# Macaron block with software-pipelined softmax FFN and linear attention: PSUM layout of the FFN output projection and its two readers

A Trainium2 kernel in raw Bass, reviewed for correctness before it was run.

## The reference

~~~python
import numpy as np
import jax
import jax.numpy as jnp
def _softmax(x, axis=-1):
    return jax.nn.softmax(x, axis=axis)
def _gelu(x):
    return jax.nn.gelu(x, approximate=True)
def _silu(x):
    return jax.nn.silu(x)
def _sigmoid(x):
    return jax.nn.sigmoid(x)
def _layernorm(x, axis=-1, eps=1e-05):
    m = jnp.mean(x, axis=axis, keepdims=True)
    v = jnp.var(x, axis=axis, keepdims=True)
    return (x - m) / jnp.sqrt(v + eps)
def _scatter_add(tgt, idx, src, axis=0):
    return tgt.at[idx].add(src)
def _segment_sum(src, seg, n):
    return jax.ops.segment_sum(src, seg, n)
kernel_name = 'mk_macaron_d1_jaxref_r4_939477'
def setup_inputs(seed: int=0):
    np.random.seed(seed)
    _w = jnp.asarray
    def _L0_attn_setup():
        import jax, jax.numpy as jnp
        import numpy as np
        B, N, D, H = (2, 512, 256, 8)
        DH = D // H
        key = jax.random.key(seed)
        k0, k1, k2 = jax.random.split(key, 3)
        s = 1.0 / np.sqrt(D).astype(np.float32)
        return {'x': jax.random.normal(k0, (B, N, D), dtype=jnp.float32), 'w_qkv': jax.random.normal(k1, (3 * D, D), dtype=jnp.float32) * s, 'b_qkv': jnp.zeros((3 * D,), dtype=jnp.float32), 'w_o': jax.random.normal(k2, (D, D), dtype=jnp.float32) * s, 'b_o': jnp.zeros((D,), dtype=jnp.float32)}
    _L0_attn_in = _L0_attn_setup()
    def _L0_ffn_setup():
        import jax, jax.numpy as jnp
        import numpy as np
        from functools import partial
        HEADS = 16
        EPS = 1e-12
        def _l2_normalize(z):
            n = jnp.linalg.norm(z, axis=-1, keepdims=True)
            return z / jnp.maximum(n, EPS)
        key = jax.random.key(seed)
        kx, kq, kk, kv, ko, kf = jax.random.split(key, 6)
        B, S, D, L = (2, 512, 256, 256)
        scale = 0.02
        return {'x': jax.random.normal(kx, (B, S, D), dtype=jnp.float32), 'Wq': jax.random.normal(kq, (D, L), dtype=jnp.float32) * scale, 'Wk': jax.random.normal(kk, (D, L), dtype=jnp.float32) * scale, 'Wv': jax.random.normal(kv, (D, L), dtype=jnp.float32) * scale, 'Wo': jax.random.normal(ko, (L, D), dtype=jnp.float32) * scale, 'Wff': jax.random.normal(kf, (D, D), dtype=jnp.float32) * scale}
    _L0_ffn_in = _L0_ffn_setup()
    _d = {'L0_attn_x': _L0_attn_in['x'], 'L0_attn_w_qkv': _L0_attn_in['w_qkv'], 'L0_attn_b_qkv': _L0_attn_in['b_qkv'], 'L0_attn_w_o': _L0_attn_in['w_o'], 'L0_attn_b_o': _L0_attn_in['b_o'], 'L0_ffn_Wq': _L0_ffn_in['Wq'], 'L0_ffn_Wk': _L0_ffn_in['Wk'], 'L0_ffn_Wv': _L0_ffn_in['Wv'], 'L0_ffn_Wo': _L0_ffn_in['Wo'], 'L0_ffn_Wff': _L0_ffn_in['Wff']}
    _x0 = _d['L0_attn_x']
    _d['L0_attn_x'] = jax.random.normal(jax.random.fold_in(jax.random.key(seed), 1), (8, 1024, 256), dtype=_x0.dtype)
    del _x0
    return _d
def reference(L0_attn_x, L0_attn_w_qkv, L0_attn_b_qkv, L0_attn_w_o, L0_attn_b_o, L0_ffn_Wq, L0_ffn_Wk, L0_ffn_Wv, L0_ffn_Wo, L0_ffn_Wff):
    def _L0_attn_ref(x, w_qkv, b_qkv, w_o, b_o):
        import jax, jax.numpy as jnp
        import numpy as np
        B, N, D, H = (2, 512, 256, 8)
        DH = D // H
        b, n, d = x.shape
        h = H
        dh = d // h
        qkv = x @ w_qkv.T + b_qkv
        qkv = qkv.reshape(b, n, 3, dh, h)
        qkv = jnp.transpose(qkv, (2, 0, 4, 1, 3))
        q, k, v = (qkv[0], qkv[1], qkv[2])
        attn = jnp.einsum('bhik,bhjk->bhij', q, k)
        out = jnp.einsum('bhik,bhkj->bhij', attn, v)
        out = jnp.transpose(out, (0, 2, 1, 3)).reshape(b, n, d)
        return out @ w_o.T + b_o
    def _L0_ffn_ref(x, Wq, Wk, Wv, Wo, Wff):
        import jax, jax.numpy as jnp
        import numpy as np
        from functools import partial
        HEADS = 16
        EPS = 1e-12
        def _l2_normalize(z):
            n = jnp.linalg.norm(z, axis=-1, keepdims=True)
            return z / jnp.maximum(n, EPS)
        B, S, D = x.shape
        H = HEADS
        L = Wq.shape[1]
        dh = L // H
        def split_heads(t):
            return t.reshape(B, S, H, dh).transpose(0, 2, 1, 3).reshape(B * H, S, dh)
        q = split_heads(x @ Wq)
        k = split_heads(x @ Wk)
        v = split_heads(x @ Wv)
        scores = jnp.einsum('bqd,bkd->bkq', q, k) / jnp.sqrt(jnp.asarray(D, x.dtype))
        attn = jax.nn.softmax(scores, axis=-1)
        out = jnp.einsum('bkq,bkv->bqv', attn, v)
        z = out.reshape(B, H, S, dh).transpose(0, 2, 1, 3).reshape(B, S, L)
        z = z @ Wo
        z = _l2_normalize(z)
        z = z @ Wff
        z = _l2_normalize(z)
        z = jax.nn.gelu(z, approximate=False)
        return z
    x = L0_attn_x
    x = x + 0.5 * _L0_ffn_ref(_layernorm(x, axis=-1), L0_ffn_Wq, L0_ffn_Wk, L0_ffn_Wv, L0_ffn_Wo, L0_ffn_Wff)
    x = x + _L0_attn_ref(_layernorm(x, axis=-1), L0_attn_w_qkv, L0_attn_b_qkv, L0_attn_w_o, L0_attn_b_o)
    x = x + 0.5 * _L0_ffn_ref(_layernorm(x, axis=-1), L0_ffn_Wq, L0_ffn_Wk, L0_ffn_Wv, L0_ffn_Wo, L0_ffn_Wff)
    return x
_drawn_inputs = setup_inputs
def setup_inputs(seed=0):
    import zlib
    import numpy as np
    out = dict(_drawn_inputs(seed))
    spreads = {'L0_attn_b_qkv': (0.0, 0.1), 'L0_attn_b_o': (0.0, 0.8)}
    factors = {'L0_ffn_Wq': 8.0, 'L0_ffn_Wk': 8.0}
    for name, (base, spread) in spreads.items():
        noise = np.random.default_rng([zlib.crc32(name.encode()), seed]).standard_normal(out[name].shape)
        drawn = base * np.exp(spread * noise) if base else spread * noise
        out[name] = jnp.asarray(drawn.astype(out[name].dtype))
    for name, factor in factors.items():
        out[name] = (out[name] * factor).astype(out[name].dtype)
    return out
~~~

## The kernel before

This version failed with a data race:

~~~text
PsumBankConflict: PSUM bank conflict (core 0): DVE READ(ring) and the earlier Activation READ(ring) both use PSUM bank 4, partitions 0-31, and nothing orders them: the earlier instruction is Activation instruction #21 and engine DVE is only synchronized with Activation instructions through #18. Two engines may not access one 2048-byte PSUM bank within the same 32-partition quadrant at the same time, reads included and whether or not their bytes overlap (here partitions 0-127 on Activation and 0-127 on DVE): the bank is one single-ported RAM per partition and the hardware does not arbitrate. On trn2 the NEFF runs to completion and NRT reports TRAINIUM_NC_ERROR_TYPE_PSUM_COLLISION (NRT_EXEC_COMPLETED_WITH_ERR, code 1004), a colliding read can return corrupted data and a colliding Activation or DVE write is mostly dropped; measured for every pairing of a PE write, an Activation read or write and a DVE read or write in one block, clean across quadrants and across banks. Order the two with a semaphore wait, or put them on different banks. (neuron-cc's scheduler fences such pairs, in a pass concourse does not run; Tile serializes the accesses to each PSUM bank.)
Prior Instruction I-1459 : ACT Activation wait:S[filled_u]>=R[Activation_tmp_1456] out=[dt.float32@squares_set:[[256, 128], [1, 256]], dt.float32@sumsq_u_set:[[8, 128], [1, 1]]] in=[dt.float32@ring_set+2048:[[3072, 128], [1, 256]], 0, 1, 0] func=ActivationFunctionType.Square  update:S[u_act]++1
[cut]
~~~

~~~python
import concourse.bass as bass
from concourse import mybir
from contextlib import ExitStack
def build_macaron(nc, x_in, w_qkv, b_qkv, w_o, b_o, Wq, Wk, Wv, Wo, Wff, out):
    f32, bf16 = mybir.dt.float32, mybir.dt.bfloat16
    ALU, ACT, AX = mybir.AluOpType, mybir.ActivationFunctionType, mybir.AxisListType
    B, N, D = x_in.shape
    P = 128
    DC = D // P
    NT = N // P
    BANK = 512
    NB = N // BANK
    FH, FD = 16, D // 16
    AH = 8
    QUARTERS = 4
    HQ = FH // QUARTERS
    TILES = FH * NT
    GROUPS = TILES // HQ
    QT = TILES // QUARTERS
    QG = GROUPS // QUARTERS
    HALVES = 2
    EG = 3
    NM = 8
    SLOTS = 3
    PHASES = 2 * B
    LINEAR = B + 1
    LN_EPS, NORM_EPS2 = 1e-5, 1e-24
    SCORE_SCALE = float(D) ** -0.5
    TERMS = [(0, 0), (0, 1), (1, 0), (1, 1), (0, 2), (2, 0), (1, 2), (2, 1)]
    STACK = 16 * len(TERMS) * HQ
    assert len(TERMS) * FD == P
    xs = nc.dram_tensor("x_slots", (3 * B, N, D), f32, kind="Internal").ap()
    def tokens(rows):
        return rows.rearrange("(t p) d -> p t d", p=P)
    def phase_steps(tiles, prep, post, linear):
        at = {}
        def put(tile, *step):
            at.setdefault(tile, []).append(step)
        if post:
            for t in range(NT):
                put(2 + 3 * t, "u", t)
            put(26, "u_floor")
            put(26, "u_norm")
            put(29, "w_floor")
            put(29, "w_norm")
            put(33, "gelu")
            for k in range(2):
                put(35 + 2 * k, "x1", k)
            if linear:
                for t in range(NT):
                    put(37 + t, "ln2_stats", t)
                put(46, "ln2_aggr")
                put(47, "ln2_rstd")
                for t in range(NT):
                    put(50 + t, "xn2", t)
                put(60, "gram", 0)
                put(64, "gram", 1)
                put(67, "xt2", 0)
                put(70, "T")
                put(73, "xt2", 1)
                put(77, "VK")
                put(84, "G")
                put(91, "H")
                for k in range(4):
                    put(94 + k, "xbias", k)
                for k in range(4):
                    put(100 + 3 * k, "y", k)
        if prep:
            for t in range(NT):
                put(6 + 2 * t, "ln_stats", t)
            put(22, "ln_aggr")
            put(23, "ln_rstd")
            for t in range(NT):
                put(26 + t, "xn", t)
            for dh in range(DC):
                put(36 + 3 * dh, "xt", dh)
            for i in range(4):
                put(42 + 3 * i, "qk", i)
            for k in range(4):
                put(54 + 3 * k, "v", k)
            for i in range(4, 8):
                put(112 + 3 * (i - 4), "qk", i)
        if not tiles:
            order = []
            for t in sorted(at):
                order += at[t]
            if prep:
                order.sort(key=lambda s: s[0] == "v")
            return order
        order = [("v_swap",)]
        for t in range(TILES):
            order += at.get(t, [])
            order.append(("tile", t))
            if t % HQ == 1 and t > HQ:
                order.append(("recip", t // HQ - 1))
            if t % HQ == 1 and t >= 2 * HQ:
                order.append(("av", t // HQ - 2, 0))
            if t % HQ == 3 and t >= 2 * HQ:
                order.append(("av", t // HQ - 2, 1))
            if t == TILES // 2 + 12:
                order.append(("z", 0))
        order.append(("recip", GROUPS - 1))
        for g in (GROUPS - 2, GROUPS - 1):
            for n in range(NB):
                order.append(("av", g, n))
        order.append(("z", 1))
        return order
    PSUM_STEPS = {"tile", "u", "gram", "xt2", "T", "VK", "G", "H", "y", "xt", "qk", "v"}
    PER = {"tile": TILES, "u": NT, "gram": DC, "xt2": DC, "T": 1, "VK": 1, "G": 1, "H": 1, "y": 4,
           "xt": DC, "qk": 8, "v": 4}
    prologue = phase_steps(False, True, False, False)
    linear_body = phase_steps(True, True, True, True)
    plain_body = phase_steps(True, True, True, False)
    epilogue = phase_steps(False, False, True, False)
    ctx = ExitStack()
    with ctx:
        def sb(name, shape, dt=f32):
            return ctx.enter_context(nc.sbuf_tensor(name, shape, dt))
        def sem(name):
            return ctx.enter_context(nc.semaphore(name))
        wqkv = sb("ffn_wqkv", [P, DC, 3 * D])
        wow = sb("ffn_wo_wowff", [P, DC, 2 * D])
        wkv = sb("attn_wkv", [P, DC, 2 * D])
        wqn = sb("attn_wq_rows", [P, DC, D])
        wop = sb("attn_wo_cols", [P, DC, D])
        brow = sb("attn_bkv_row", [1, 2 * D])
        nbrow = sb("attn_nbv_row", [1, 2 * D])
        bqc = sb("attn_bq_col", [P, DC])
        bqb = sb("attn_bq_wide", [P, DC, P])
        bob = sb("attn_bo_wide", [P, D])
        ident = sb("identity", [P, P])
        mask = sb("head_mask", [P, AH])
        half_neg = sb("minus_half", [P, NT])
        zero = sb("zero", [P, 1])
        E = sb("exp_ring", [P, EG * HQ, N])
        stack = [sb(f"kq_stack{i}", [P, 2, HQ, N], bf16) for i in range(2)]
        parts = [sb(f"kq_parts{h}", [P, 6, N], bf16) for h in range(HALVES)]
        qstage = sb("kq_stage", [P, 2, BANK])
        resid = sb("kq_rest", [P, BANK])
        vnext = sb("v_next", [P, NT, D])
        vcur = sb("v_now", [P, NT, D])
        vsc = [sb(f"v_scaled{a}", [P, EG, HQ, 2 * FD]) for a in range(2)]
        negmax = sb("neg_max", [P, NM])
        sums = sb("exp_sums", [P, EG, HQ])
        rsum = sb("exp_rsums", [P, EG, HQ])
        zT = sb("o_T", [P, HALVES, N])
        xp = sb("x_prep", [P, NT, D])
        xr = sb("x_post", [P, NT, D])
        XT = sb("xn_T", [P, DC, N])
        XT2 = xp[:].rearrange("p (c t) d -> p c (t d)", c=DC)
        wb = sb("w_xn2", [P, NT, D + 1])
        junk = sb("squares", [P, D])
        stats = sb("bn_stats", [P, NT, 6])
        mv = sb("bn_mv", [P, NT, 2])
        rstd = sb("rstd", [P, NT])
        stats2 = sb("bn_stats2", [P, NT, 6])
        mv2 = sb("bn_mv2", [P, NT, 2])
        rstd2 = sb("rstd2", [P, NT])
        ssu = sb("sumsq_u", [P, NT])
        ssw = sb("sumsq_w", [P, NT])
        unorm = sb("u_rnorm", [P, NT])
        sink = sb("wait_sink", [P, 1])
        gsc = sb("gelu_scale", [P, NT])
        S = sb("gram_then_vk", [P, DC, D + 1])
        VK = S
        T = sb("t_then_g", [P, DC, D])
        G = T
        H = sb("h", [P, DC, D])
        rrow = sb("r_row", [1, 2 * D])
        biasw = sb("bias_wide", [P, D])
        ring = ctx.enter_context(nc.psum_tensor("ring", [P, SLOTS, NB, BANK], f32))
        O = ctx.enter_context(nc.psum_tensor("o_acc", [P, NB, BANK], f32))
        tmp = E[:, 0, :].rearrange("p (a n) -> p a n", a=4)
        wo_T, wff_sb = tmp[:, 0:2, :], tmp[:, 2:4, :]
        kv_rows = E[:, 1, :].rearrange("p (a n) -> p a n", a=4)
        wo_rows = E[:, 2, 0:2 * D].rearrange("p (a n) -> p a n", a=2)
        wo_perm = E[:, 2, 2 * D:4 * D].rearrange("p (a n) -> p a n", a=2)
        w_loaded = sem("w_loaded")
        x_copied = sem("x_copied")
        xp_loaded = sem("xp_loaded")
        xr_loaded = sem("xr_loaded")
        x_stored = sem("x_stored")
        out_stored = sem("out_stored")
        stacked = [sem(f"stacked{i}") for i in range(2)]
        const_ready = sem("const_ready")
        const_dve = sem("const_dve")
        setup_pe = sem("setup_pe")
        setup_act = sem("setup_act")
        filled = {k: sem(f"filled_{k}") for k in sorted(PSUM_STEPS)}
        max_ready = sem("max_ready")
        exp_done = sem("exp_done")
        rsum_ready = sem("rsum_ready")
        vsc_ready = sem("vsc_ready")
        av_done = sem("av_done")
        v_swapped = sem("v_swapped")
        z_act = sem("z_act")
        u_act = sem("u_act")
        w_sq = sem("w_sq")
        w_dve = sem("w_dve")
        u_floored = sem("u_floored")
        w_floored = sem("w_floored")
        norm_step = sem("norm_step")
        var_ready = sem("var_ready")
        var2_ready = sem("var2_ready")
        gelu_done = sem("gelu_done")
        x1_done = sem("x1_done")
        ln_stats = sem("ln_stats")
        ln_aggr = sem("ln_aggr")
        rstd_ready = sem("rstd_ready")
        xn_ready = sem("xn_ready")
        xt_act = sem("xt_act")
        qk_act = sem("qk_act")
        split_step = sem("split_step")
        v_act = sem("v_act")
        ln2_stats = sem("ln2_stats")
        ln2_aggr = sem("ln2_aggr")
        rstd2_ready = sem("rstd2_ready")
        xn2_ready = sem("xn2_ready")
        xt2_act = sem("xt2_act")
        gram_act = sem("gram_act")
        T_act = sem("T_act")
        VK_dve = sem("VK_dve")
        G_act = sem("G_act")
        H_act = sem("H_act")
        bias_dve = sem("bias_dve")
        xbias_done = sem("xbias_done")
        y_dve = sem("y_dve")
        FREED = {"tile": [exp_done], "u": [u_act, w_dve], "gram": [gram_act], "xt2": [xt2_act],
                 "T": [T_act], "VK": [VK_dve], "G": [G_act], "H": [H_act, bias_dve],
                 "y": [y_dve], "xt": [xt_act], "qk": [qk_act], "v": [v_act]}
        PREP = {"xt", "qk", "v"}
        def index(step):
            return step[1] if len(step) > 1 else 0
        def before(p, kind):
            return (p + 1) * PER[kind] if kind in PREP else p * PER[kind]
        def slots_of(steps):
            found, n, had = {}, 0, {}
            for s in steps:
                if s[0] in PSUM_STEPS:
                    found[s] = (n % SLOTS, had.get(n % SLOTS))
                    had[n % SLOTS] = s
                    n += 1
            return found
        def sections(engine, part):
            part(prologue, -1, True)
            with engine.Fori(0, LINEAR) as p:
                part(linear_body, p, True)
            with engine.Fori(LINEAR, PHASES) as p:
                part(plain_body, p, False)
            part(epilogue, PHASES, False)
        block = ctx.enter_context(nc.Block())
        @block.sync
        def _(sp):
            sp.dma_start(xp[:], tokens(x_in[0])).then_inc(xp_loaded, 16)
            for i, w in enumerate((Wq, Wk, Wv)):
                sp.dma_start(wqkv[:, :, i * D:(i + 1) * D],
                             w.rearrange("(c p) n -> p c n", p=P)).then_inc(w_loaded, 16)
            sp.dma_start(wow[:, :, 0:D], Wo.rearrange("(c p) n -> p c n", p=P)).then_inc(w_loaded, 16)
            sp.dma_start(wff_sb, Wff.rearrange("(c p) n -> p c n", p=P)).then_inc(w_loaded, 16)
            sp.dma_start(wqn[:], w_qkv[0:D].rearrange("(c p) n -> p c n", p=P)).then_inc(w_loaded, 16)
            sp.dma_start(kv_rows, w_qkv[D:3 * D].rearrange("(c p) n -> p c n", p=P)).then_inc(w_loaded, 16)
            sp.dma_start(wo_rows, w_o.rearrange("(c p) n -> p c n", p=P)).then_inc(w_loaded, 16)
            sp.dma_start(brow[:], b_qkv[D:3 * D].rearrange("(a n) -> a n", a=1)).then_inc(w_loaded, 16)
            sp.dma_start(bqc[:], b_qkv[0:D].rearrange("(c p) -> p c", p=P), allow_slow_non_contiguous=True).then_inc(w_loaded, 16)
            sp.dma_start(bob[:], b_o.rearrange("(a n) -> a n", a=1).to_broadcast([P, D])).then_inc(w_loaded, 16)
            sp.dma_start(xs[PHASES - 1], x_in[0]).then_inc(x_copied, 16)
            sp.dma_start(xs[0:B], x_in).then_inc(x_copied, 16)
            def stack_quarter(q, split=None):
                half, a = q // 2, q % 2
                for t, (kp, qp) in enumerate(TERMS):
                    for c in range(HQ):
                        rows = FD * (2 * c + a)
                        if split is not None and (t, c) == (len(TERMS) - 1, HQ - 1):
                            sp.wait_ge(split_step, split)
                        sp.dma_start(stack[q % 2][FD * t:FD * (t + 1), :, c, :],
                                     parts[half][rows:rows + FD, kp:qp + 4:3 + qp - kp, :]
                                     ).then_inc(stacked[q % 2], 16)
            sp.wait_ge(split_step, 16)
            stack_quarter(0)
            def phase(p, linear):
                if linear:
                    sp.wait_ge(x_stored, p * 16)
                    sp.wait_ge(x_copied, 32)
                    sp.dma_start(xr[:], tokens(xs[(p + PHASES - 1) % PHASES])).then_inc(xr_loaded, 16)
                else:
                    sp.wait_ge(x_stored, LINEAR * 16)
                    sp.wait_ge(out_stored, (p - LINEAR) * 16)
                    sp.dma_start(xr[:], tokens(xs[p - 1])).then_inc(xr_loaded, 16)
                sp.wait_ge(filled["y"], (p if linear else LINEAR) * 4)
                sp.wait_ge(filled["xt"], (p + 1) * DC)
                sp.dma_start(xp[:], tokens(xs[(p + 1) % PHASES])).then_inc(xp_loaded, 16)
                for q in (1, 2, 3):
                    sp.wait_ge(filled["tile"], p * TILES + QT * (q - 1))
                    stack_quarter(q, {1: (p + 1) * 32, 3: (p + 1) * 32 + 16}.get(q))
                sp.wait_ge(filled["tile"], p * TILES + QT * (QUARTERS - 1))
                stack_quarter(0)
                if linear:
                    sp.wait_ge(y_dve, (p + 1) * 4)
                    sp.dma_start(tokens(xs[(p + PHASES - 1) % PHASES + B]), xr[:]).then_inc(x_stored, 16)
                else:
                    sp.wait_ge(x1_done, (p + 1) * 2)
                    sp.dma_start(tokens(out[p - LINEAR]), xr[:]).then_inc(out_stored, 16)
            sp.wait_ge(x_copied, 32)
            with sp.Fori(0, LINEAR) as p:
                phase(p, True)
            with sp.Fori(LINEAR, PHASES) as p:
                phase(p, False)
            sp.wait_ge(out_stored, (B - 1) * 16)
            sp.dma_start(xr[:], tokens(xs[PHASES - 1])).then_inc(xr_loaded, 16)
            sp.wait_ge(x1_done, (PHASES + 1) * 2)
            sp.dma_start(tokens(out[B - 1]), xr[:]).then_inc(out_stored, 16)
            sp.wait_ge(out_stored, B * 16)
            sp.wait_ge(stacked[0], (2 * PHASES + 1) * STACK)
            sp.wait_ge(xp_loaded, (PHASES + 1) * 16)
        @block.gpsimd
        def _(pool):
            nc.gpsimd.memset(ident[:], 0.0).then_inc(const_ready, 1)
            pool.wait_ge(const_ready, 1)
            nc.gpsimd.affine_select(out=ident[:], in_=ident[:], compare_op=ALU.not_equal, fill=1.0,
                                    base=0, pattern=[[-1, P]], channel_multiplier=1).then_inc(const_ready, 1)
            nc.gpsimd.memset(half_neg[:], -0.5).then_inc(const_ready, 1)
            nc.gpsimd.memset(zero[:], 0.0).then_inc(const_ready, 1)
            for a in range(2):
                nc.gpsimd.memset(vsc[a][:], 0.0).then_inc(const_ready, 1)
            pool.wait_ge(const_ready, 6)
            def part(steps, p, linear):
                for step in steps:
                    kind, i = step[0], index(step)
                    if kind == "ln_rstd":
                        pool.wait_ge(var_ready, p + 2)
                        nc.gpsimd.tensor_tensor(rstd[:], rstd[:], half_neg[:], ALU.pow).then_inc(rstd_ready, 1)
                    elif kind == "ln2_rstd":
                        pool.wait_ge(var2_ready, p + 1)
                        nc.gpsimd.tensor_tensor(rstd2[:], rstd2[:], half_neg[:], ALU.pow).then_inc(rstd2_ready, 1)
                    elif kind == "qk":
                        half, m, n = i // 4, (i // 2) % 2, i % 2
                        piece, rest = qstage[:, i % 2, :], resid[:]
                        zeros = zero[:, 0:1].to_broadcast([P, BANK])
                        def to(k):
                            return parts[half][:, 3 * m + k, n * BANK:(n + 1) * BANK]
                        at = (p + 1) * 32 + i * 4
                        pool.wait_ge(qk_act, (p + 1) * PER["qk"] + i + 1)
                        if i % 4 == 0 and not isinstance(p, int):
                            for s in stacked:
                                pool.wait_ge(s, p * 2 * STACK + (half + 1) * STACK)
                        nc.gpsimd.tensor_tensor(to(0), piece, zeros, ALU.add).then_inc(split_step, 1)
                        pool.wait_ge(split_step, at + 1)
                        nc.gpsimd.tensor_tensor(rest, piece, to(0), ALU.subtract).then_inc(split_step, 1)
                        pool.wait_ge(split_step, at + 2)
                        nc.gpsimd.tensor_tensor(to(1), rest, zeros, ALU.add).then_inc(split_step, 1)
                        pool.wait_ge(split_step, at + 3)
                        nc.gpsimd.tensor_tensor(to(2), rest, to(1), ALU.subtract).then_inc(split_step, 1)
                        pool.wait_ge(split_step, at + 4)
                    elif kind == "recip":
                        g = i
                        q, j = g // QG, g % QG
                        half, a = q // 2, q % 2
                        pool.wait_ge(v_swapped, p + 1)
                        pool.wait_ge(rsum_ready, p * GROUPS + g + 1)
                        if g >= EG:
                            pool.wait_ge(av_done, p * GROUPS + g - EG + 1)
                        else:
                            pool.wait_ge(av_done, p * GROUPS)
                        heads = vcur[:, j, half * P:(half + 1) * P].rearrange(
                            "p (c a d) -> p c a d", c=HQ, a=2)[:, :, a, :]
                        nc.gpsimd.tensor_tensor(
                            vsc[a][:, g % EG, :, a * FD:(a + 1) * FD], heads,
                            rsum[:, g % EG, :].unsqueeze(2).to_broadcast([P, HQ, FD]),
                            ALU.mult).then_inc(vsc_ready, 1)
                    elif kind == "u_norm":
                        a = unorm[:]
                        pool.wait_ge(u_floored, p + 1)
                        nc.gpsimd.tensor_tensor(a, ssu[:], half_neg[:], ALU.pow).then_inc(norm_step, 1)
                        pool.wait_ge(w_sq, (p + 1) * NT)
                        pool.wait_ge(norm_step, p * 5 + 1)
                        nc.gpsimd.tensor_tensor(ssw[:], ssw[:], a, ALU.mult).then_inc(norm_step, 1)
                        pool.wait_ge(norm_step, p * 5 + 2)
                        nc.gpsimd.tensor_tensor(ssw[:], ssw[:], a, ALU.mult).then_inc(norm_step, 1)
                    elif kind == "w_norm":
                        pool.wait_ge(w_floored, p + 1)
                        nc.gpsimd.tensor_tensor(ssw[:], ssw[:], half_neg[:], ALU.pow).then_inc(norm_step, 1)
                        pool.wait_ge(norm_step, p * 5 + 4)
                        nc.gpsimd.tensor_tensor(gsc[:], ssw[:], unorm[:], ALU.mult).then_inc(norm_step, 1)
                    elif kind == "xbias":
                        pool.wait_ge(bias_dve, p + 1)
                        pool.wait_ge(x1_done, (p + 1) * 2)
                        nc.gpsimd.tensor_tensor(
                            xr[:, 2 * i:2 * i + 2, :], xr[:, 2 * i:2 * i + 2, :],
                            biasw[:].unsqueeze(1).to_broadcast([P, 2, D]), ALU.add).then_inc(xbias_done, 1)
            sections(pool, part)
        @block.scalar
        def _(act):
            act.wait_ge(setup_pe, 1)
            nc.scalar.copy(wo_T, ring[:, 0, 0, :].rearrange("p (a n) -> p a n", a=2)).then_inc(setup_act, 1)
            act.wait_ge(setup_pe, 2)
            nc.scalar.copy(wkv[:], ring[:, 1, :, :]).then_inc(setup_act, 1)
            act.wait_ge(setup_pe, 3)
            nc.scalar.copy(wop[:], ring[:, 2, 0, :].rearrange("p (a n) -> p a n", a=2)).then_inc(setup_act, 1)
            act.wait_ge(setup_pe, 4)
            nc.scalar.copy(wow[:, :, D:2 * D],
                           ring[:, 0, 0, :].rearrange("p (a n) -> p a n", a=2)).then_inc(setup_act, 1)
            def part(steps, p, linear):
                slot = slots_of(steps)
                for step in steps:
                    kind, i = step[0], index(step)
                    if kind in filled and kind != "y" and kind != "VK":
                        act.wait_ge(filled[kind], before(p, kind) + i + 1)
                        ps = ring[:, slot[step][0], :, :]
                    if kind == "tile":
                        g, c = i // HQ, i % HQ
                        act.wait_ge(max_ready, p * TILES + i + 1)
                        if c == 0:
                            if g >= EG:
                                act.wait_ge(av_done, p * GROUPS + g - EG + 1)
                            else:
                                act.wait_ge(av_done, p * GROUPS)
                        nc.scalar.activation(E[:, (g % EG) * HQ + c, :].rearrange("p (b n) -> p b n", b=NB),
                                             ps, ACT.Exp, bias=negmax[:, i % NM:i % NM + 1], scale=1.0,
                                             accum_out=sums[:, g % EG, c:c + 1]).then_inc(exp_done, 1)
                    elif kind == "z":
                        act.wait_ge(av_done, p * GROUPS + (i + 1) * GROUPS // 2)
                        act.wait_ge(filled["u"], (p + 1) * NT)
                        nc.scalar.copy(zT[:, i, :].rearrange("p (b n) -> p b n", b=NB), O[:]).then_inc(z_act, 1)
                    elif kind == "u":
                        nc.scalar.activation(junk[:], ps[:, 0, 0:D], ACT.Square,
                                             accum_out=ssu[:, i:i + 1]).then_inc(u_act, 1)
                        act.wait_ge(w_dve, p * NT + i + 1)
                        nc.scalar.activation(junk[:], wb[:, i, 0:D], ACT.Square,
                                             accum_out=ssw[:, i:i + 1]).then_inc(w_sq, 1)
                    elif kind == "gelu":
                        act.wait_ge(norm_step, (p + 1) * 5)
                        for t in range(NT):
                            nc.scalar.activation(wb[:, t, 0:D], wb[:, t, 0:D], ACT.Gelu,
                                                 scale=gsc[:, t:t + 1]).then_inc(gelu_done, 1)
                    elif kind == "xt":
                        act.wait_ge(filled["qk"], (p + 1) * PER["qk"])
                        act.wait_ge(filled["v"], (p + 1) * PER["v"])
                        nc.scalar.copy(XT[:, i, :].rearrange("p (b n) -> p b n", b=NB), ps).then_inc(xt_act, 1)
                    elif kind == "xt2":
                        act.wait_ge(filled["xt"], (p + 2) * DC)
                        nc.scalar.copy(XT2[:, i, :].rearrange("p (b n) -> p b n", b=NB), ps).then_inc(xt2_act, 1)
                    elif kind == "qk":
                        if not isinstance(p, int) or i >= 2:
                            act.wait_ge(split_step, (p + 1) * 32 + 4 * (i - 1))
                        nc.scalar.activation(qstage[:, i % 2, :], ps[:, 0, :], ACT.Copy,
                                             scale=SCORE_SCALE if (i // 2) % 2 else 1.0).then_inc(qk_act, 1)
                    elif kind == "v":
                        act.wait_ge(v_swapped, p + 1)
                        nc.scalar.copy(vnext[:, 2 * i:2 * i + 2, :],
                                       ps[:, 0, :].rearrange("p (a n) -> p a n", a=2)).then_inc(v_act, 1)
                    elif kind == "gram":
                        act.wait_ge(filled["G"], p)
                        nc.scalar.copy(S[:, i, :], ps[:, 0, 0:D + 1]).then_inc(gram_act, 1)
                    elif kind == "T":
                        act.wait_ge(filled["H"], p)
                        nc.scalar.copy(T[:], ps[:, 0, :].rearrange("p (a n) -> p a n", a=2)).then_inc(T_act, 1)
                        nc.scalar.copy(rrow[:], ps[0:1, 1, :]).then_inc(T_act, 1)
                    elif kind == "G":
                        nc.scalar.copy(G[:], ps[:, 0, :].rearrange("p (a n) -> p a n", a=2)).then_inc(G_act, 1)
                    elif kind == "H":
                        act.wait_ge(filled["y"], p * PER["y"])
                        nc.scalar.copy(H[:], ps[:, 0, :].rearrange("p (a n) -> p a n", a=2)).then_inc(H_act, 1)
            sections(act, part)
        @block.vector
        def _(dve):
            dve.wait_ge(const_ready, 6)
            nc.vector.tensor_reduce(mask[:], ident[:].rearrange("p (k j) -> p j k", j=AH),
                                    axis=AX.X, op=ALU.add).then_inc(const_dve, 1)
            nc.vector.memset(zT[:], 0.0).then_inc(const_dve, 1)
            nc.vector.memset(wb[:, :, D:D + 1], 1.0).then_inc(const_dve, 1)
            dve.wait_ge(w_loaded, 11 * 16)
            nc.vector.memset(nbrow[:, 0:D], 0.0).then_inc(const_dve, 1)
            for ec in range(DC):
                nc.vector.tensor_copy(wo_perm[:, ec, :].rearrange("p (d h) -> p d h", h=AH),
                                      wo_rows[:, ec, :].rearrange("p (h d) -> p d h", h=AH)
                                      ).then_inc(const_dve, 1)
            nc.vector.tensor_scalar(nbrow[:, D:2 * D], brow[:, D:2 * D], float(N), None,
                                    ALU.mult).then_inc(const_dve, 1)
            nc.vector.tensor_copy(bqb[:], bqc[:].unsqueeze(2).to_broadcast([P, DC, P])).then_inc(const_dve, 1)
            def part(steps, p, linear):
                slot = slots_of(steps)
                for step in steps:
                    kind, i = step[0], index(step)
                    if kind in ("tile", "u", "VK", "H", "y"):
                        dve.wait_ge(filled[kind], before(p, kind) + i + 1)
                        ps = ring[:, slot[step][0], :, :]
                    if kind == "tile":
                        nc.vector.tensor_reduce(negmax[:, i % NM:i % NM + 1], ps, axis=AX.XY, op=ALU.max,
                                                negate=True).then_inc(max_ready, 1)
                    elif kind == "v_swap":
                        dve.wait_ge(v_act, (p + 1) * PER["v"])
                        dve.wait_ge(vsc_ready, p * GROUPS)
                        nc.vector.tensor_copy(vcur[:], vnext[:]).then_inc(v_swapped, 1)
                    elif kind == "recip":
                        dve.wait_ge(exp_done, p * TILES + HQ * (i + 1))
                        nc.vector.reciprocal(rsum[:, i % EG, :], sums[:, i % EG, :]).then_inc(rsum_ready, 1)
                    elif kind == "u":
                        dve.wait_ge(filled["xt2"], p * DC if linear else LINEAR * DC)
                        nc.vector.tensor_copy(wb[:, i, 0:D], ps[:, 0, D:2 * D]).then_inc(w_dve, 1)
                    elif kind == "x1":
                        k = NT // 2
                        dve.wait_ge(xr_loaded, (p + 1) * 16)
                        dve.wait_ge(gelu_done, p * NT + (i + 1) * k)
                        nc.vector.scalar_tensor_tensor(
                            out=xr[:, i * k:(i + 1) * k, :], in0=wb[:, i * k:(i + 1) * k, 0:D], scalar=0.5,
                            in1=xr[:, i * k:(i + 1) * k, :], op0=ALU.mult, op1=ALU.add).then_inc(x1_done, 1)
                    elif kind == "ln_stats":
                        dve.wait_ge(xp_loaded, (p + 2) * 16)
                        nc.vector.bn_stats(stats[:, i, :], xp[:, i, :]).then_inc(ln_stats, 1)
                    elif kind == "ln_aggr":
                        dve.wait_ge(ln_stats, (p + 2) * NT)
                        nc.vector.memset(sink[:], 0.0)
                        for t in range(NT):
                            nc.vector.bn_aggr(mv[:, t, :], stats[:, t, :]).then_inc(ln_aggr, 1)
                    elif kind == "ln_rstd":
                        dve.wait_ge(ln_aggr, (p + 2) * NT)
                        nc.vector.tensor_scalar(rstd[:], mv[:, :, 1], LN_EPS, None, ALU.add).then_inc(var_ready, 1)
                    elif kind == "xn":
                        dve.wait_ge(rstd_ready, p + 2)
                        nc.vector.tensor_scalar(xp[:, i, :], xp[:, i, :], mv[:, i, 0:1], rstd[:, i:i + 1],
                                                ALU.subtract, ALU.mult).then_inc(xn_ready, 1)
                    elif kind == "ln2_stats":
                        dve.wait_ge(x1_done, p * 2 + i // 4 + 1)
                        nc.vector.bn_stats(stats2[:, i, :], xr[:, i, :]).then_inc(ln2_stats, 1)
                    elif kind == "ln2_aggr":
                        dve.wait_ge(ln2_stats, (p + 1) * NT)
                        nc.vector.memset(sink[:], 0.0)
                        for t in range(NT):
                            nc.vector.bn_aggr(mv2[:, t, :], stats2[:, t, :]).then_inc(ln2_aggr, 1)
                    elif kind == "ln2_rstd":
                        dve.wait_ge(ln2_aggr, (p + 1) * NT)
                        nc.vector.tensor_scalar(rstd2[:], mv2[:, :, 1], LN_EPS, None, ALU.add).then_inc(var2_ready, 1)
                    elif kind == "u_floor":
                        dve.wait_ge(u_act, (p + 1) * NT)
                        nc.vector.tensor_scalar(ssu[:], ssu[:], NORM_EPS2, None, ALU.max).then_inc(u_floored, 1)
                    elif kind == "w_floor":
                        dve.wait_ge(norm_step, p * 5 + 3)
                        nc.vector.tensor_scalar(ssw[:], ssw[:], NORM_EPS2, None, ALU.max).then_inc(w_floored, 1)
                    elif kind == "xn2":
                        dve.wait_ge(rstd2_ready, p + 1)
                        nc.vector.tensor_scalar(wb[:, i, 0:D], xr[:, i, :], mv2[:, i, 0:1], rstd2[:, i:i + 1],
                                                ALU.subtract, ALU.mult).then_inc(xn2_ready, 1)
                    elif kind == "VK":
                        for jc in range(DC):
                            nc.vector.tensor_tensor(
                                VK[:, jc, 0:D].rearrange("p (k j) -> p k j", j=AH),
                                ps[:, 0, jc * D:(jc + 1) * D].rearrange("p (k j) -> p k j", j=AH),
                                mask[:].unsqueeze(1).to_broadcast([P, D // AH, AH]),
                                ALU.mult).then_inc(VK_dve, 1)
                    elif kind == "H":
                        dve.wait_ge(xbias_done, p * 4)
                        nc.vector.tensor_tensor(biasw[:], ps[:, 1, 0:D], bob[:], ALU.add).then_inc(bias_dve, 1)
                    elif kind == "y":
                        dve.wait_ge(xbias_done, p * 4 + i + 1)
                        nc.vector.tensor_tensor(
                            xr[:, 2 * i:2 * i + 2, :], ps[:, 0, :].rearrange("p (a n) -> p a n", a=2),
                            xr[:, 2 * i:2 * i + 2, :], ALU.add).then_inc(y_dve, 1)
            sections(dve, part)
        @block.tensor
        def _(pe):
            mm = nc.tensor.matmul
            pe.wait_ge(const_ready, 6)
            pe.wait_ge(w_loaded, 11 * 16)
            for lc in range(DC):
                for mc in range(DC):
                    last = nc.tensor.transpose(ring[:, 0, 0, mc * D + lc * P:mc * D + (lc + 1) * P],
                                               wow[:, lc, mc * P:(mc + 1) * P], ident[:])
            last.then_inc(setup_pe, 1)
            for ic in range(2 * DC):
                for dc in range(DC):
                    last = nc.tensor.transpose(ring[:, 1, dc, ic * P:(ic + 1) * P],
                                               kv_rows[:, ic, dc * P:(dc + 1) * P], ident[:])
            last.then_inc(setup_pe, 1)
            pe.wait_ge(const_dve, 8)
            for ec in range(DC):
                for jc in range(DC):
                    last = nc.tensor.transpose(ring[:, 2, 0, jc * D + ec * P:jc * D + (ec + 1) * P],
                                               wo_perm[:, ec, jc * P:(jc + 1) * P], ident[:])
            last.then_inc(setup_pe, 1)
            pe.wait_ge(setup_act, 1)
            for lc in range(DC):
                for mc in range(DC):
                    last = mm(ring[:, 0, 0, lc * D:(lc + 1) * D], wo_T[:, mc, lc * P:(lc + 1) * P],
                              wff_sb[:, mc, :], start=(mc == 0), stop=(mc == DC - 1))
            last.then_inc(setup_pe, 1)
            pe.wait_ge(setup_act, 4)
            def part(steps, p, linear):
                slot = slots_of(steps)
                if not (isinstance(p, int) and p < 0):
                    pe.wait_ge(exp_done, p * TILES)
                    pe.wait_ge(v_act, (p + 1) * PER["v"])
                for step in steps:
                    kind, i = step[0], index(step)
                    if kind in PSUM_STEPS:
                        where, had = slot[step]
                        ps = ring[:, where, :, :]
                        if had is not None:
                            done = before(p, had[0]) + index(had) + 1
                            for s in FREED[had[0]]:
                                pe.wait_ge(s, done * (2 if s in (T_act, VK_dve) else 1))
                    if kind == "tile":
                        q, j, c = i // QT, (i % QT) // HQ, i % HQ
                        if i % QT == 0:
                            pe.wait_ge(stacked[q % 2], p * 2 * STACK + (q // 2 + 1) * STACK)
                        kq = stack[q % 2]
                        for n in range(NB):
                            last = mm(ps[:, n, :], kq[:, 0, c, j * P:(j + 1) * P],
                                      kq[:, 1, c, n * BANK:(n + 1) * BANK], start=True, stop=True)
                        last.then_inc(filled["tile"], 1)
                    elif kind == "av":
                        g, n = i, step[2]
                        q, j = g // QG, g % QG
                        half, a = q // 2, q % 2
                        if n == 0:
                            pe.wait_ge(vsc_ready, p * GROUPS + g + 1)
                            if a == 0 and j == 0:
                                pe.wait_ge(z_act, p * HALVES + half)
                        for c in range(HQ):
                            last = mm(O[32 * c:32 * c + 32, n, :], vsc[a][:, g % EG, c, :],
                                      E[:, (g % EG) * HQ + c, n * BANK:(n + 1) * BANK],
                                      start=(a == 0 and j == 0), stop=(a == 1 and j == QG - 1))
                        if n == NB - 1:
                            last.then_inc(av_done, 1)
                    elif kind == "u":
                        pe.wait_ge(z_act, p * HALVES)
                        for h in range(HALVES):
                            last = mm(ps[:, 0, :], zT[:, h, i * P:(i + 1) * P], wow[:, h, :],
                                      start=(h == 0), stop=(h == HALVES - 1))
                        last.then_inc(filled["u"], 1)
                    elif kind in ("xt", "xt2"):
                        src = xp if kind == "xt" else wb
                        if kind == "xt":
                            pe.wait_ge(xn_ready, (p + 2) * NT)
                        else:
                            pe.wait_ge(xn2_ready, (p + 1) * NT)
                        for t in range(NT):
                            col = (t % 4) * P
                            last = nc.tensor.transpose(ps[:, t // 4, col:col + P],
                                                       src[:, t, i * P:(i + 1) * P], ident[:])
                        last.then_inc(filled[kind], 1)
                    elif kind == "qk":
                        half, m, n = i // 4, (i // 2) % 2, i % 2
                        col = (D if m == 0 else 0) + half * P
                        pe.wait_ge(xt_act, (p + 2) * DC)
                        for dc in range(DC):
                            last = mm(ps[:, 0, :], wqkv[:, dc, col:col + P],
                                      XT[:, dc, n * BANK:(n + 1) * BANK], start=(dc == 0), stop=(dc == DC - 1))
                        last.then_inc(filled["qk"], 1)
                    elif kind == "v":
                        pe.wait_ge(xt_act, (p + 2) * DC)
                        for k in range(2):
                            t = 2 * i + k
                            for dc in range(DC):
                                last = mm(ps[:, 0, k * D:(k + 1) * D], XT[:, dc, t * P:(t + 1) * P],
                                          wqkv[:, dc, 2 * D:3 * D], start=(dc == 0), stop=(dc == DC - 1))
                        last.then_inc(filled["v"], 1)
                    elif kind == "gram":
                        pe.wait_ge(xn2_ready, (p + 1) * NT)
                        for t in range(NT):
                            last = mm(ps[:, 0, 0:D + 1], wb[:, t, i * P:(i + 1) * P], wb[:, t, :],
                                      start=(t == 0), stop=(t == NT - 1))
                        last.then_inc(filled["gram"], 1)
                    elif kind == "T":
                        pe.wait_ge(gram_act, (p + 1) * DC)
                        for mc in range(DC):
                            for kc in range(DC):
                                mm(ps[:, 0, mc * D:(mc + 1) * D], S[:, kc, mc * P:(mc + 1) * P],
                                   wkv[:, kc, 0:D], start=(kc == 0), stop=(kc == DC - 1))
                        for kc in range(DC):
                            mm(ps[0:1, 1, :], S[:, kc, D:D + 1], wkv[:, kc, :],
                               start=(kc == 0), stop=False)
                        mm(ps[0:1, 1, :], ident[0:1, 0:1], nbrow[:],
                           start=False, stop=True).then_inc(filled["T"], 1)
                    elif kind == "VK":
                        pe.wait_ge(T_act, (p + 1) * 2)
                        for jc in range(DC):
                            o = ps[:, 0, jc * D:(jc + 1) * D]
                            for dc in range(DC):
                                mm(o, wkv[:, dc, D + jc * P:D + (jc + 1) * P], T[:, dc, :],
                                   start=(dc == 0), stop=False)
                            mm(o, rrow[0:1, D + jc * P:D + (jc + 1) * P], brow[0:1, 0:D],
                               start=False, stop=False)
                            last = mm(o, brow[0:1, D + jc * P:D + (jc + 1) * P], rrow[0:1, 0:D],
                                      start=False, stop=True)
                        last.then_inc(filled["VK"], 1)
                    elif kind == "G":
                        pe.wait_ge(VK_dve, (p + 1) * 2)
                        for ic in range(DC):
                            for jc in range(DC):
                                last = mm(ps[:, 0, ic * D:(ic + 1) * D], VK[:, jc, ic * P:(ic + 1) * P],
                                          wop[:, jc, :], start=(jc == 0), stop=(jc == DC - 1))
                        last.then_inc(filled["G"], 1)
                    elif kind == "H":
                        pe.wait_ge(G_act, p + 1)
                        for dc in range(DC):
                            for ic in range(DC):
                                mm(ps[:, 0, dc * D:(dc + 1) * D], wqn[:, ic, dc * P:(dc + 1) * P],
                                   G[:, ic, :], start=(ic == 0), stop=(ic == DC - 1))
                        for ic in range(DC):
                            last = mm(ps[:, 1, 0:D], bqb[:, ic, :], G[:, ic, :],
                                      start=(ic == 0), stop=(ic == DC - 1))
                        last.then_inc(filled["H"], 1)
                    elif kind == "y":
                        pe.wait_ge(H_act, p + 1)
                        pe.wait_ge(xt2_act, (p + 1) * DC)
                        for k in range(2):
                            t = 2 * i + k
                            for dc in range(DC):
                                last = mm(ps[:, 0, k * D:(k + 1) * D], XT2[:, dc, t * P:(t + 1) * P],
                                          H[:, dc, :], start=(dc == 0), stop=(dc == DC - 1))
                        last.then_inc(filled["y"], 1)
            sections(pe, part)
_INS = ['L0_attn_x', 'L0_attn_w_qkv', 'L0_attn_b_qkv', 'L0_attn_w_o', 'L0_attn_b_o', 'L0_ffn_Wq',
        'L0_ffn_Wk', 'L0_ffn_Wv', 'L0_ffn_Wo', 'L0_ffn_Wff']
_OUTS = [((8, 1024, 256), 'float32')]
def kernel(**inputs):
    import numpy as _np
    import concourse.bacc as _bacc
    from concourse import mybir as _mybir
    from concourse.bass_utils import run_bass_kernel_spmd as _run
    nc = _bacc.Bacc("TRN2", target_bir_lowering=False, num_devices=1)
    arrays, args = {}, []
    for name in _INS:
        a = _np.ascontiguousarray(inputs[name])
        arrays[f"in_{name}"] = a
        args.append(nc.dram_tensor(f"in_{name}", a.shape, _mybir.dt.from_np(a.dtype), kind="ExternalInput").ap())
    for i, (shape, dtype) in enumerate(_OUTS):
        dt = _mybir.dt.from_np(_np.dtype(dtype))
        args.append(nc.dram_tensor(f"out_{i}", shape, dt, kind="ExternalOutput").ap())
    build_macaron(nc, *args)
    r = _run(nc, [arrays], core_ids=[0])
    return r.results[0]["out_0"]
~~~

## The change

The output-projection step `u` multiplies each token tile of `zT` by `Wo` and by the folded `Wo·Wff`. ScalarE then takes the row norm of the first product while VectorE evacuates the second. The change puts the two products in the two PSUM banks of the step's ring slot, one accumulation group per bank. The two engines can then read at the same time without sharing a bank.

~~~diff
--- before.py
+++ after.py
@@ -495,9 +495,9 @@
                         dve.wait_ge(exp_done, p * TILES + HQ * (i + 1))
                         nc.vector.reciprocal(rsum[:, i % EG, :], sums[:, i % EG, :]).then_inc(rsum_ready, 1)
                     elif kind == "u":
                         dve.wait_ge(filled["xt2"], p * DC if linear else LINEAR * DC)
-                        nc.vector.tensor_copy(wb[:, i, 0:D], ps[:, 0, D:2 * D]).then_inc(w_dve, 1)
+                        nc.vector.tensor_copy(wb[:, i, 0:D], ps[:, 1, 0:D]).then_inc(w_dve, 1)
                     elif kind == "x1":
                         k = NT // 2
                         dve.wait_ge(xr_loaded, (p + 1) * 16)
                         dve.wait_ge(gelu_done, p * NT + (i + 1) * k)
@@ -622,11 +622,13 @@
                         if n == NB - 1:
                             last.then_inc(av_done, 1)
                     elif kind == "u":
                         pe.wait_ge(z_act, p * HALVES)
-                        for h in range(HALVES):
-                            last = mm(ps[:, 0, :], zT[:, h, i * P:(i + 1) * P], wow[:, h, :],
-                                      start=(h == 0), stop=(h == HALVES - 1))
+                        for n in range(2):
+                            for h in range(HALVES):
+                                last = mm(ps[:, n, 0:D], zT[:, h, i * P:(i + 1) * P],
+                                          wow[:, h, n * D:(n + 1) * D],
+                                          start=(h == 0), stop=(h == HALVES - 1))
                         last.then_inc(filled["u"], 1)
                     elif kind in ("xt", "xt2"):
                         src = xp if kind == "xt" else wb
                         if kind == "xt":
~~~

## The check

The check is the build for the chip, then a run in the instruction-level simulator with its race detector on. The run must end, and the outputs must be finite and agree with the reference within bounds. The ways it can end:

A. it passes
B. a data race: two accesses to the same memory (SBUF, PSUM or DRAM) that nothing orders, a PSUM bank conflict among them
C. a semaphore race: a wait that different increments can meet, or an increment or clear that is not ordered with a wait and can change what the wait sees
D. deadlock or hang: instructions wait on each other for ever, whether the build finds the cycle, the simulator stops, or the run times out
E. NaN or inf turns up in an output or on the way
F. wrong values: finite, but they differ from the reference by more than the check allows
G. a read of memory that was never written or still holds another tile's data, or an access out of bounds
H. the build refuses the kernel: no space, an operand or instruction that the hardware rules do not allow, or a check of the builder such as low-precision accumulation
I. the chip stops the program with an error

## The review, before the run

**The changed step.** PE now writes `ps[:, n, 0:D]` with `wow[:, h, n * D:(n + 1) * D]`. Bank 0 holds z·Wo and bank 1 holds z·Wo·Wff, each with its own start/stop pair over `h`.
- ACT squares `ps[:, 0, 0:D]` and DVE copies `ps[:, 1, 0:D]`, so the reported bank-4 pair is gone. The PSUM page of the Trainium skill forbids two engines in one bank and quadrant even for two reads; separate banks are clean.
- `last.then_inc(filled["u"], 1)` follows both groups in PE order.
- `FREED["u"] = [u_act, w_dve]` makes PE wait for both readers before reusing the slot. In phase 0, `u 0` has slot 2 and tile 4 takes it next.

**Other shared PSUM.**
- `tile`: ACT waits `max_ready` after the DVE maximum.
- `H`: ACT reads bank 0 and DVE reads bank 1.
- `T`, `xt`, `qk`, `v`, `gram` and `G` have ACT as their only reader; `VK` and `y` have only DVE.
- At section starts, `exp_done` and `v_act` cover the last three slot users.

**DMA semaphores.**
- `w_loaded` gets 11 increments of 16 against a wait of `11 * 16`.
- Each stacked quarter gives 32 × 16 = 512. PE's `p * 2 * STACK + (q // 2 + 1) * STACK` matches all four quarters.
- The last DMA of quarters 1 and 3 waits on `split_step`, which covers the `parts` that the following quarter reads.

**Rings.** `E`, `sums`, `rsum` and `vsc` are three groups deep. The wait `av_done >= p*GROUPS + g - EG + 1` covers reuse of each. `negmax` is eight deep against three slots.

**First trip.** `zT` is zeroed, so u and w are 0. The floors give 1e12 and 1e24, and Gelu of 0 is 0, so nothing is infinite. `const_dve` reaches 8, as PE expects.

**Same-engine overwrite.** Two ACT squares write `junk` with no wait on each other. Nobody reads it and the engine is in order, so this is a small doubt.

**O accumulator and `z`, the least trusted place.** The constants are TILES = 128, HQ = 4, GROUPS = 32 and QG = 8. Half 0 is groups 0–15, and group 16 has `half = 1, a = 0, j = 0`.

The schedule places `("av", t // HQ - 2, 0)` at `t % HQ == 1`:
- `av(15, 1)` comes after tile 71.
- `av(16, 0)` comes after tile 73, since 73 // 4 − 2 = 16.
- `z 0` is placed at `t == TILES // 2 + 12`, which is after tile 76.

At `av(16, 0)` PE executes `pe.wait_ge(z_act, p * HALVES + half)`, which in phase 0 is `z_act >= 1`. The only increment comes from ACT's `z` step, so `z 0` must run first.

ACT runs its list in order and must finish tiles 74, 75 and 76 before `z 0`. For tile 74 it waits `filled["tile"] >= 75`. PE issues tile 74 only after `av(16, 0)`. PE therefore waits for ACT's `z 0` while ACT waits for PE's tile 74.

No other engine increments either semaphore. The ring slots cannot help, because PE's stream itself is blocked. DVE stops at the maximum of tile 74, and SP and Pool stall behind them.

Position 76 would fit a lag of three groups, with `av(15, 1)` at 75 and `av(16, 0)` at 77. The code uses a lag of two, as `t // HQ - 2` and the tail `(GROUPS - 2, GROUPS - 1)` show. The copy would have to come after `av(15, 1)` and before tile 74, for instance at `TILES // 2 + 8`.

**Does anything fail earlier?** The earlier run reached the first `u`, so build, setup and prologue are clear. From there to tile 73 of phase 0, the `wb`, `xr`, `xp`, `XT` and `S` hazards each have a wait (`filled["xt2"]`, `xr_loaded`, `filled["xt"]`, `filled["qk"]`, `filled["G"]`). No unwritten read was found.

Chances: A 2%, B 5%, C 1%, D 89%, E 0.5%, F 1%, G 0.5%, H 0.5%, I 0.5%.

Forecast: D

## The result

The version failed with a data race.

~~~text
RaceCondition: Single-core race (core 0)
WRITE(squares) without proper synchronization with prior op WRITE(squares) which is Activation instruction #21, but this WRITE is only synchronized with Activation instructions through #18.
Prior Instruction I-1459 : ACT Activation wait:S[filled_u]>=R[Activation_tmp_1456] out=[dt.float32@squares_set:[[256, 128], [1, 256]], dt.float32@sumsq_u_set:[[8, 128], [1, 1]]] in=[dt.float32@ring_set+2048:[[3072, 128], [1, 256]], 0, 1, 0] func=ActivationFunctionType.Square  update:S[u_act]++1
Current Instruction I-1461 : ACT Activation wait:S[w_dve]>=R[Activation_tmp_1456] out=[dt.float32@squares_set:[[256, 128], [1, 256]], dt.float32@sumsq_w_set:[[8, 128], [1, 1]]] in=[dt.float32@w_xn2_set:[[2056, 128], [1, 256]], 0, 1, 0] func=ActivationFunctionType.Square  update:S[w_sq]++1
~~~

## The repair

A later version passed the same check. Against the failing version:

~~~diff
--- before.py
+++ after.py
@@ -97,7 +97,7 @@
                 order.append(("av", t // HQ - 2, 0))
             if t % HQ == 3 and t >= 2 * HQ:
                 order.append(("av", t // HQ - 2, 1))
-            if t == TILES // 2 + 12:
+            if t == TILES // 2 + 7:
                 order.append(("z", 0))
         order.append(("recip", GROUPS - 1))
         for g in (GROUPS - 2, GROUPS - 1):
@@ -149,7 +149,6 @@
         XT = sb("xn_T", [P, DC, N])
         XT2 = xp[:].rearrange("p (c t) d -> p c (t d)", c=DC)
         wb = sb("w_xn2", [P, NT, D + 1])
-        junk = sb("squares", [P, D])
         stats = sb("bn_stats", [P, NT, 6])
         mv = sb("bn_mv", [P, NT, 2])
         rstd = sb("rstd", [P, NT])
@@ -225,7 +224,7 @@
         bias_dve = sem("bias_dve")
         xbias_done = sem("xbias_done")
         y_dve = sem("y_dve")
-        FREED = {"tile": [exp_done], "u": [u_act, w_dve], "gram": [gram_act], "xt2": [xt2_act],
+        FREED = {"tile": [exp_done], "u": [w_sq], "gram": [gram_act], "xt2": [xt2_act],
                  "T": [T_act], "VK": [VK_dve], "G": [G_act], "H": [H_act, bias_dve],
                  "y": [y_dve], "xt": [xt_act], "qk": [qk_act], "v": [v_act]}
         PREP = {"xt", "qk", "v"}
@@ -422,10 +421,10 @@
                         act.wait_ge(filled["u"], (p + 1) * NT)
                         nc.scalar.copy(zT[:, i, :].rearrange("p (b n) -> p b n", b=NB), O[:]).then_inc(z_act, 1)
                     elif kind == "u":
-                        nc.scalar.activation(junk[:], ps[:, 0, 0:D], ACT.Square,
+                        nc.scalar.activation(ps[:, 0, 0:D], ps[:, 0, 0:D], ACT.Square,
                                              accum_out=ssu[:, i:i + 1]).then_inc(u_act, 1)
                         act.wait_ge(w_dve, p * NT + i + 1)
-                        nc.scalar.activation(junk[:], wb[:, i, 0:D], ACT.Square,
+                        nc.scalar.activation(ps[:, 1, 0:D], ps[:, 1, 0:D], ACT.Square,
                                              accum_out=ssw[:, i:i + 1]).then_inc(w_sq, 1)
                     elif kind == "gelu":
                         act.wait_ge(norm_step, (p + 1) * 5)
~~~

## Which parts matter

Each of these was run through the same check:

- only the part of the repair at lines 100 to 100 (from `if t == TILES // 2 + 12:`) of the failing version: failed with a data race, as before
- only the part of the repair at lines 228 to 228 (from `FREED = {"tile": [exp_done], "u": [u_act, w_dve], "gram": [gram_act], `) of the failing version: failed with a data race, as before
- only the part of the repair at lines 425 to 428 (from `nc.scalar.activation(junk[:], ps[:, 0, 0:D], ACT.Square,`) of the failing version: failed with a data race ("PsumBankConflict: PSUM bank conflict (core 0): PE WRITE(ring) and the earlier Activation WRITE(ring) both use PSUM bank 5, partitions 0-31, and nothing orders them: the earlier instruction is Activation instruction #22 and engine PE is only synchronized with Activation instructions through #21. Two engines may not access one 2048-byte PSUM bank within the same 32-partition quadrant at the same time, reads included and whether or not their bytes overlap (here partitions 0-127 on Activation and 0-127 on PE): the bank is one single-ported RAM per partition ")
- the repair without its part at lines 100 to 100 (from `if t == TILES // 2 + 12:`) of the failing version: deadlocked ("DeadlockException: Deadlock detected! / simulate(): machine quiescent with 22 timeline(s) still parked — deadlock: /   core 0 I-2022: parked on SemWait { wait: SyncWait { sync_type: semaphore, id: 118, ant_name: Some("filled_tile"), wait_mode: sem_ge_reg, wait_value: None, wait_reg: Some("Activation_tmp_2019") }, receive_overhead_ns: 4 }")
- the repair without its part at lines 152 to 152 (from `junk = sb("squares", [P, D])`) of the failing version: passed the check
- the repair without its part at lines 228 to 228 (from `FREED = {"tile": [exp_done], "u": [u_act, w_dve], "gram": [gram_act], `) of the failing version: failed with a data race ("PsumBankConflict: PSUM bank conflict (core 0): PE WRITE(ring) and the earlier Activation WRITE(ring) both use PSUM bank 5, partitions 0-31, and nothing orders them: the earlier instruction is Activation instruction #22 and engine PE is only synchronized with Activation instructions through #21. Two engines may not access one 2048-byte PSUM bank within the same 32-partition quadrant at the same time, reads included and whether or not their bytes overlap (here partitions 0-127 on Activation and 0-127 on PE): the bank is one single-ported RAM per partition ")

## Why

The fault is in ACT's `u` step, which the change left alone. The first square writes `junk[:]` from `ps[:, 0, 0:D]` and raises `u_act`. The second, after `act.wait_ge(w_dve, p * NT + i + 1)`, writes `junk[:]` again from `wb[:, i, 0:D]`. No wait makes the second start after the first has finished. For these two squares the checker does not take order on one engine as completion.

The wait on `w_dve` carries no news of the first square. DVE raises `w_dve` after waiting for `filled["u"]` and `filled["xt2"]`. It does not wait for that square's `u_act` before the copy.

The numbers in the message can be counted, starting from 1. ACT runs 4 setup copies, then in the prologue 2 `xt`, 8 `qk` and 4 `v`, which makes 18. In phase 0 ACT's work begins with tile 0 (#19), tile 1 (#20), then `u 0`, whose squares are #21 and #22. The input `ring_set+2048` fits, since `u 0` has slot 2, which is banks 4 and 5.

DVE's last news of ACT is `dve.wait_ge(v_act, (p + 1) * PER["v"])` at `v_swap`, so it knows ACT through #18. PE knows no more, because `had` is `None` for the first three slots of a section. Hence "only synchronized with Activation instructions through #18".

The same two lines stood in the earlier version, which stopped first at the DVE read of bank 4. The change cured that conflict and let the run go on to this race.

**The repair of the race.** Lines 425 to 428 drop the shared destination. Each square now writes over its own input, bank 0 for the first and bank 1 for the second, and the second still waits for DVE's copy out of bank 1. This removes the overlap rather than hiding it.

It needs line 228 as well. The second square now uses the slot's bank 1, so PE must wait for `w_sq` before reuse. Alone, lines 425 to 428 failed with PE's write against ACT #22 in bank 5: `u_act` and `w_dve` gave PE only #21. Leaving line 228 out of the repair gave the same message. Line 228 alone failed as before.

**A second, separate fault.** Line 100 has nothing to do with the race, and alone it failed as before. Without it the repair deadlocked, so the failing version also holds a deadlock behind the race.

In PE's order, `("av", 16, 0)` comes after tile 73 and before tile 74, and executes `pe.wait_ge(z_act, p * HALVES + half)`, which is 1 in phase 0. In ACT's order, tiles 74 to 76 come before `z 0`, which raises `z_act`. ACT waits at tile 74 for PE's fill, and PE waits at `av 16` for ACT's `z 0`. With `TILES // 2 + 7`, `z 0` comes after tile 71 and after the second half of `av 15`, before tile 72.

The deletion of `junk` at line 152 is only cleanup; the repair without it passed.

The printed deadlock text shows one ACT wait on `filled_tile`, with neither tile nor trip. The tiles named here come from the code. A wait on `u_act` before the second square, or a second scratch buffer, was not run. Either deals with the reported pair, but by the code not with the epilogue: there `u 1` follows `u 0` with no tile between and with `had` still `None` in PE, so the first square of `u 1` would still write a scratch buffer without news of the square of `u 0` that last wrote it.

## On a chip

The race on `junk` would probably do no harm: the code never reads that buffer, the two sums go to different tensors (`ssu`, `ssw`), and the Trainium skill's TensorE page calls ScalarE's queue strict FIFO. This case was not measured on a chip. The deadlock behind it would hang a chip as well, which rests on the code's waits and the simulator run.

## The review in hindsight

The review named a real fault, the `z 0` cycle, with the right tiles; the run without line 100 confirms a deadlock. It was not the first failure.

The step that went wrong is "Nobody reads it and the engine is in order, so this is a small doubt." The review had found the exact pair of writes. It then weighed harm to the values, where the question was whether a race detector sees an order. It assumed that program order on one engine counts as that order.

The kernel itself argues otherwise. Pool waits on its own `norm_step` between its steps, and DVE waits on its own `ln_stats` and `ln_aggr`. The two squares have only `w_dve`, and a walk back through DVE's waits ends at `v_act`, before tile 0.

The paragraph "Does anything fail earlier?" lists `wb`, `xr`, `xp`, `XT` and `S` but not `junk`. Yet `u 0` comes before tile 2, and the deadlock needs tile 74, so this doubt had to be closed before choosing D.

## What to carry to other kernels

In hand-synchronised code, two writes by ACT, DVE or Pool to one scratch buffer need a wait that leads back to the first write's completion, or an explicit drain, even if nobody reads the buffer. Follow the semaphore between them to its producer and ask what that producer had itself waited for. When a scratch output moves into a shared PSUM slot, the release list of that slot must name the new last user. When several faults are found, order them by when the run reaches them: the earliest one reached decides the first failure, and curing it can uncover the next.
